# A change to a kernel

A Trainium2 kernel in raw Bass. Each change is traced through the code before it is run; then its result is given, and at the end why.

## The inputs

From the reference program:

~~~python
kernel_name = 'mk_cond_seq_d1_seqx_r2_43efc5'
~~~

The reference program's inputs, by name, type and shape:

~~~text
x: float32 [8, 512, 512]
cond_1024: float32 [8, 512]
L0_cond_wq: float32 [512, 512]
L0_cond_wk: float32 [128, 512]
L0_cond_wv: float32 [128, 512]
L0_cond_wo: float32 [512, 512]
L0_cond_w1: float32 [2048, 512]
L0_cond_b1: float32 [2048]
L0_cond_w2: float32 [512, 2048]
L0_cond_b2: float32 [512]
L0_cond_wc: float32 [3072, 512]
L0_cond_bc: float32 [3072]
~~~

## The kernel

This version passes the check below. Parts that the changes do not touch are left out, as marked.

~~~python
import concourse.bass as bass
from concourse import mybir
from contextlib import ExitStack
P = 128
B, N, D = 8, 512, 512
HKV, R, HD = 4, 4, 32
DFF = 2048
TT = N // P
KD = D // P
NJ = DFF // P
RING = 3
WEIGHTS_AHEAD = 2
NC = 4 * KD
SH1, SC1, SH2, SC2 = (i * KD for i in range(4))
EPS = 1e-5
# ... lines 16 to 23 stand in the diff
    (0, 1): ("", "", "VT", ""),
    (0, 2): ("T1", "T2", "", ""),
    (0, 3): ("", "T3", "Ka", ""),
    (1, 0): ("Kb", "", "Kc", "Kd O0abc"),
    (1, 1): ("O0d", "", "O1a", "O1b"),
    (1, 2): ("", "O1c", "O1d Q0ab", "Q0c"),
    (1, 3): ("Q0d", "", "O2a", ""),
    (2, 0): ("O2b", "O2c", "", "O2d"),
    (2, 1): ("", "", "O3a", "O3b"),
    (2, 2): ("O3c", "O3d Q1a", "", ""),
    (2, 3): ("", "Q1b", "Q1c", "Q1d"),
    (3, 0): ("", "Q2a", "Q2b", "Q2c"),
    (3, 1): ("", "", "Q2d", "Va"),
    (3, 2): ("", "Vb", "Vc", ""),
    (3, 3): ("", "Vd", "", ""),
}
LAST_FILL = {
# ... lines 41 to 43 left out
    (0, 3): ("", "", "T0", ""),
# ... lines 45 to 79 left out
def parts_of(token):
# ... lines 81 to 83 left out
    return name, ["abcd".index(c) for c in token[len(name):]]
def fill(n, has_last, has_next):
    if n < 0 or n >= BEATS:
        return []
    slot, r = divmod(n, R)
    found = [parts_of(token) for token in (FILL if has_next else LAST_FILL)[divmod(slot, TT)][r].split()]
    return [(name, quarters) for name, quarters in found if has_last or name[0] != "O"]
def ended(n, has_last, has_next):
# ... lines 92 to 102 stand in the diff
class Units:
    def __init__(self, order, base):
        self.at = {name: i for i, name in enumerate(order)}
        self.order, self.base = order, base
# ... lines 107 to 110 left out
    def taken(self, name):
        who = TAKER[name[0]]
        mine = [n for n in self.order if TAKER[n[0]] == who]
        return self.base[who] + (mine.index(name) + 1)
    def after(self):
        return {k: self.base[k] + n for k, n in sizes(self.order).items()}
def sizes(order):
    return {"all": len(order), "act": sum(TAKER[n[0]] == "act" for n in order),
            "dve": sum(TAKER[n[0]] == "dve" for n in order)}
# ... lines 120 to 146 left out
def layer_kernel(nc, x, cond, wq, wk, wv, wo, w1, b1, w2, b2, wc, bc, out):
# ... lines 148 to 153 left out
    def as_f32(ap):
        return ap.bitcast(f32)
    with ExitStack() as ctx:
        def sb(stack, name, shape, dt=f32):
            return stack.enter_context(nc.sbuf_tensor(name, shape, dt))
        def ps(stack, name, shape, dt=f32):
            return stack.enter_context(nc.psum_tensor(name, shape, dt))
        def sem(name):
            return ctx.enter_context(nc.semaphore(name))
# ... lines 163 to 176 left out
        gate_now = sb(ctx, "gate_now", [P, D])
        gated = [sb(ctx, f"gated{i}", [P, D]) for i in range(2)]
        x1_stored = sem("x1_stored")
        w_loaded = [sem(f"w_ring{i}") for i in range(RING)]
        def load_weights(sp, j):
            sp.dma_start(as_f32(spare[j % RING][0][:, :]), w1[j * P:j * P + P, :]).then_inc(w_loaded[j % RING], 16)
# ... lines 183 to 186 left out
        with attn_ctx:
# ... lines 188 to 191 left out
            first, store_x1, banks_taken, banks_count = attention(
                nc, f32, f32r, ALU, ACT, AX, sb, ps, sem, as_f32, seq_dram, ident, cond_cols, bias_cols, neg_half, norm_bufs,
                norm_sems, spare, resid, gate_now, gated, x1_stored, load_weights, wk_t, wv_t, x, cond, wq, wk, wv, wo,
                b1, wc, bc, x1_dram, gate_dram)
        second, turn_weights, weights_high, weights_low = mlp(nc, f32, f32r, ALU, ACT, sb, ps, sem, as_f32, seq_dram, ident, cond_cols, bias_cols, neg_half, norm_bufs,
                     spare, resid, gate_now, gated, store_x1, x1_stored, banks_taken, banks_count, w_loaded, load_weights, b2, x1_dram, gate_dram, out)
        with nc.Block() as block:
            @block.sync
            def _(sp):
# ... lines 201 to 203 left out
            def _(pool):
# ... lines 205 to 207 left out
            def _(act):
# ... lines 209 to 211 left out
            def _(dve):
# ... lines 213 to 215 left out
            def _(pe):
                first[4](pe, turn_weights)
                second[4](pe)
def attention(nc, f32, f32r, ALU, ACT, AX, sb, ps, sem, as_f32, seq_dram, ident, cond_cols, bias_cols, neg_half, norm_bufs,
              norm_sems, spare, resid, gate_now, gated, x1_stored, load_weights, wk_t, wv_t, x, cond, wq, wk, wv, wo,
              b1, wc, bc, x1_dram, gate_dram):
    xa, stats, mean_var, var_eps, rstd, shift_col, cond_now, h = norm_bufs
    x_loaded, stats_done, moments_done, eps_added, rstd_ready, shift_ready, normed = norm_sems
    with ExitStack() as st:
        k_part, q_part = spare[0], spare[1:]
        scaled_mean = sb(st, "scaled_mean", [P, TT])
        v_full = sb(st, "v_full", [P, N])
        v = sb(st, "v", [P, TT, P])
        k_stack = sb(st, "k_stack", [P, HKV, N], f32r)
        q_stack = sb(st, "q_stack", [P, HKV, R, N], f32r)
        neg_max = sb(st, "neg_max", [P, 2, ROWS])
        max_row = [sb(st, f"max_row{i}", [ROWS, P], f32r) for i in range(2)]
        probs = [sb(st, f"probs{i}", [P, R, N]) for i in range(TT)]
        probs_sum = sb(st, "probs_sum", [P, R, N])
        ones = sb(st, "ones", [P, HD])
        inverse = sb(st, "inverse", [P, N])
        attn_raw = sb(st, "attn_raw", [P, N])
        attn = [sb(st, f"attn{i}", [P, HKV + 1, N], f32r) for i in range(2)]
        key_bank = [ps(st, f"key_bank{i}", [P, N]) for i in range(2)]
        row_bank = [ps(st, f"row_bank{i}", [P, N]) for i in range(2)]
# ... lines 241 to 247 stand in the diff
        c_row = silu_row = v_full[0:B, :]
        raw = {"c0": probs[0][:, :, :], "c1": probs[1][:, :, :], "q": probs[2][:, :, :], "c2": probs[3][:, :, :],
# ... lines 250 to 263 stand in the diff
        cond_copied = sem("cond_copied")
        modulated, h_hi, k_hi, q_hi = sem("modulated"), sem("h_hi"), sem("k_hi"), sem("q_hi")
        k_stacked = [sem(f"k_stacked{g}") for g in range(HKV)]
        q_stacked = [[sem(f"q_stacked{i}{r}") for r in range(R)] for i in range(2)]
# ... lines 268 to 275 left out
        cond_bank, small_bank = sum_bank, pv_bank
        SILU_AT, B1_AT = len(TURNED) * KD * B, len(TURNED) * KD * B + KD * B
        proj_ready = sem("proj_ready")
        proj_taken = {"act": sem("proj_taken_act"), "dve": sem("proj_taken_dve")}
        ident_zero, ident_ready, half_ready = sem("ident_zero"), sem("ident_ready"), sem("half_ready")
# ... lines 281 to 290 stand in the diff
            return w_banks[u % RAW if u < EARLY else u % 2]
        def w_back(u):
            return max([p for p in range(u) if w_bank(p) is w_bank(u)], default=None)
# ... lines 294 to 303 stand in the diff
        STACKED = 3 * 16
        def group_no(b, g):
            return b * HKV + g
        def attn_at(i, b, g):
            if b == B - 1:
                return wq_t[i][:, g, :]
            return attn[i][:, HKV if b % 2 == 1 and g == 0 else g, :]
        def gpsimd_last(g, u):
            sums = [(g * GROUP + (kt + 1) * R, "sum", kt) for kt in range(1, adds_in(B - 1) + 1)]
            ends = [(n + 2, "resid", int(name[1])) for n in range(BEATS) for name in ended(n, True, False) if name[0] == "O"]
            return sorted(sums + [e for e in ends if e[0] // GROUP == g or (g == HKV - 1 and e[0] >= BEATS)])
        def adds_in(b):
            return TT - 2 if b == B - 1 else TT - 1
# ... lines 317 to 322 left out
        def exps_no(b, g, kt):
            return b * (HKV * TT * R) + (g * TT + kt) * R
# ... lines 325 to 344 left out
        def on_sync(sp):
            def load_x(src, b):
                sp.dma_start(xa[:, :, :], seq_dram(src, b)).then_inc(x_loaded, 16)
            def load_resid(b):
                if b > 0:
                    sp.wait_ge(x1_stored, b * 16)
                sp.dma_start(gate_now[:, :], gate_dram[bass.ds(b, 1), 0, :].partition_broadcast(P)
                             .rearrange("p a d -> p (a d)")).then_inc(gate_loaded, 16)
                sp.dma_start(resid[:, :, :], seq_dram(x, b)).then_inc(resid_loaded, 16)
            def stack_k(g):
                for row, part in ((0, 0), (1, 0), (2, 1)):
                    sp.dma_start(as_f32(k_stack[HD * row:HD * row + HD, g, :]),
                                 as_f32(k_part[part][HD * g:HD * g + HD, :])).then_inc(k_stacked[g], 16)
            def stack_q(u, g):
                sp.wait_ge(proj_taken["dve"], u.taken(f"Q{g}"))
                for r in range(R):
                    for row, part in ((0, 0), (1, 1), (2, 0)):
                        sp.dma_start(as_f32(q_stack[HD * row:HD * row + HD, g, r, :]),
                                     as_f32(q_part[g % 2][part][HD * r:HD * r + HD, :])).then_inc(q_stacked[g % 2][r], 16)
            def stack_max(b, g):
                sp.wait_ge(row_taken, row_no(b, g, ROWS) + 1)
                for part in range(2):
                    row = as_f32(q_stack[STACK + part:STACK + part + 1, g, :, :])
                    sp.dma_start(row.rearrange("o r n -> o (r n)"), as_f32(max_row[part][:, :])).then_inc(max_stacked, 16)
            def load_raw(name, w):
# ... lines 370 to 382 stand in the diff
                load_x(x, 0)
                load_raw("k", wk)
# ... lines 385 to 400 stand in the diff
                sp.wait_ge(proj_taken["dve"], u.taken("K"))
                stack_k(0)
                stack_q(u, 0)
                stack_k(1)
                stack_q(u, 1)
                stack_max(0, 0)
                stack_k(2)
                sp.wait_ge(part_biased, 6)
# ... lines 409 to 415 stand in the diff
                    sp.wait_ge(keys_scored, exps_no(b, 0, 0))
                stack_k(3)
                stack_q(seq_units(b - 1, b > 1, True) if has_last else before_units(), 2)
                stack_max(b, 1)
# ... lines 420 to 423 left out
                if has_next:
                    sp.wait_ge(proj_ready, u.ready("T3"))
# ... lines 426 to 454 left out
            for b in range(1, B - 2):
                sequence(b, True, True)
            sequence(B - 2, True, True, is_second_last=True)
            sequence(B - 1, True, False)
            after(B - 1)
        def on_gpsimd(pool):
# ... lines 461 to 465 left out
            def add_probs(b, g, kt):
                pool.wait_ge(exp_done, exps_no(b, g, kt) + R)
                if kt > 1:
                    pool.wait_ge(added, adds_no(b, g) + (kt - 1))
                first_in = probs[0] if kt == 1 else probs_sum
                nc.gpsimd.tensor_tensor(probs_sum[:, :, :], first_in[:, :, :], probs[kt][:, :, :],
                                        ALU.add).then_inc(added, 1)
            def add_resid(b, tt, u):
# ... lines 474 to 476 left out
                nc.gpsimd.tensor_tensor(resid[:, tt, :], resid[:, tt, :], gated[tt % 2][:, :],
                                        ALU.add).then_inc(x1_added, 1)
            def before():
                nc.gpsimd.memset(ident[:, :], 0.0).then_inc(ident_zero, 1)
# ... lines 481 to 487 stand in the diff
                pool.wait_ge(consts_ready, 1)
                nc.gpsimd.memset(ones[:, :], 1.0).then_inc(consts_ready, 1)
                rstd_of(0)
                rstd_of(1)
            def sequence(b, has_last, has_next):
                u = seq_units(b, has_last, has_next)
                for g in range(HKV):
                    if has_last or g > 0:
                        pool.wait_ge(sums_ready, group_no(b, g))
                    if not has_next:
                        for _, what, i in gpsimd_last(g, u):
# ... lines 499 to 514 left out
        def on_scalar(act, weights_high):
            def copy_cond(b):
                half = slice(0, 2 * KD) if b < B else slice(2 * KD, NC)
# ... lines 518 to 521 left out
                nc.scalar.activation(cond_now[:, half], cond_cols[:, b % B, half], ACT.Copy).then_inc(cond_copied, 1)
            def add_eps(b):
                act.wait_ge(moments_done, b * TT + TT)
                nc.scalar.activation(var_eps[:, :], mean_var[:, :, 1], ACT.Copy, bias=EPS).then_inc(eps_added, 1)
            def shift_of(b):
                act.wait_ge(mean_scaled, b + 1)
                nc.scalar.activation(shift_col[:, :], scaled_mean[:, :], ACT.Copy, scale=-1.0).then_inc(shift_ready, 1)
# ... lines 529 to 541 left out
            def h_high(b, u, kt):
                act.wait_ge(modulated, b * KD + (kt + 1))
                nc.scalar.activation(h[0][:, kt, :], proj_bank[u.bank(f"T{kt}")][:, :], ACT.Copy).then_inc(h_hi, 1)
            def k_high(b, u, is_first=False):
# ... lines 546 to 548 left out
                nc.scalar.activation(k_part[0][:, :], proj_bank[u.bank("K")][:, :], ACT.Copy).then_inc(k_hi, 1)
# ... lines 550 to 556 left out
            def take_v(u):
                act.wait_ge(proj_ready, u.ready("V"))
                nc.scalar.activation(v_full[:, :], proj_bank[u.bank("V")][:, :], ACT.Copy).then_inc(proj_taken["act"], 1)
            def take_vt(b, u, has_last):
# ... lines 561 to 563 left out
                nc.scalar.activation(v[:, :, :].rearrange("p t n -> p (t n)"), proj_bank[u.bank("VT")][:, :],
                                     ACT.Copy).then_inc(proj_taken["act"], 1)
            def max_high(b, g, is_first=False):
# ... lines 567 to 570 left out
                nc.scalar.activation(max_row[0][:, :], row_bank[g % 2][0:ROWS, 0:P], ACT.Copy).then_inc(max_hi, 1)
            def exp(b, g, kt, r, has_last):
                if r == 0 and (has_last or g > 0):
                    act.wait_ge(pv_done, tile_no(b, g, kt) - (TT - 1))
                    last = (b, g - 1) if g > 0 else (b - 1, HKV - 1)
                    if kt <= adds_in(last[0]):
                        act.wait_ge(added, adds_no(*last) + max(kt, 1))
# ... lines 578 to 580 left out
                nc.scalar.activation(probs[kt][:, r, :], key_bank[r % 2][:, :], ACT.Exp).then_inc(exp_done, 1)
            def copy_pv(b, g, is_first=False):
# ... lines 583 to 585 left out
                nc.scalar.activation(attn_raw[:, :], pv_bank[:, :], ACT.Copy).then_inc(pv_copied, 1)
            def log_sums(b, g, is_first=False):
# ... lines 588 to 591 left out
                nc.scalar.activation(inverse[:, :], sum_bank[:, :], ACT.Ln).then_inc(log_done, 1)
            def invert(b, g):
                act.wait_ge(log_done, group_no(b, g) + 1)
                nc.scalar.activation(inverse[:, :], inverse[:, :], ACT.Exp, scale=-1.0).then_inc(inverse_ready, 1)
            def attn_high(b, g):
                act.wait_ge(attn_scaled, group_no(b, g) + 1)
                nc.scalar.activation(attn_at(0, b, g), sum_bank[:, :], ACT.Copy).then_inc(attn_hi, 1)
            def silu():
                act.wait_ge(c_loaded, 16)
# ... lines 601 to 614 stand in the diff
                for token in FRONT:
                    name = token if token[0] in "WMBXNSrstCb" else parts_of(token)[0]
# ... lines 617 to 622 stand in the diff
                        add_eps(int(token[1]))
                    elif token[0] == "N":
                        shift_of(int(token[1]))
                        for tt in range(TT):
# ... lines 627 to 629 left out
                    elif token[0] == "T":
                        if token == "T0":
# ... lines 632 to 640 left out
            def beat(b, n, u, has_last, has_next):
                g, (kt, r) = n // GROUP, divmod(n % GROUP, R)
# ... lines 643 to 694 left out
        def on_vector(dve, weights_low):
# ... lines 696 to 702 left out
            def h_low(b, kt, u):
                dve.wait_ge(h_hi, b * KD + (kt + 1))
                nc.vector.tensor_tensor(h[1][:, kt, :], proj_bank[u.bank(f"T{kt}")][:, :], as_f32(h[0][:, kt, :]),
                                        ALU.subtract).then_inc(proj_taken["dve"], 1)
            def k_low(b, u):
                dve.wait_ge(k_hi, b + 1)
                nc.vector.tensor_tensor(k_part[1][:, :], proj_bank[u.bank("K")][:, :], as_f32(k_part[0][:, :]),
                                        ALU.subtract).then_inc(proj_taken["dve"], 1)
            def q_low(b, g, u):
                dve.wait_ge(q_hi, group_no(b, g) + 1)
                nc.vector.scalar_tensor_tensor(out=q_part[g % 2][1][:, :], in0=proj_bank[u.bank(f"Q{g}")][:, :],
                                               scalar=SCORE_SCALE, in1=as_f32(q_part[g % 2][0][:, :]),
                                               op0=ALU.mult, op1=ALU.subtract).then_inc(proj_taken["dve"], 1)
# ... lines 716 to 719 left out
            def max_low(b, g):
                dve.wait_ge(max_hi, group_no(b, g) + 1)
                nc.vector.tensor_tensor(max_row[1][:, :], row_bank[g % 2][0:ROWS, 0:P],
                                        as_f32(max_row[0][:, :]), ALU.subtract).then_inc(row_taken, 1)
            def refine(b, g):
                dve.wait_ge(inverse_ready, group_no(b, g) + 1)
                nc.vector.tensor_tensor(sum_bank[:, :], sum_bank[:, :], inverse[:, :], ALU.mult).then_inc(sums_taken, 1)
            def reciprocal(b, g):
                dve.wait_ge(sums_taken, group_no(b, g) + 1)
                nc.vector.scalar_tensor_tensor(out=sum_bank[:, :], in0=sum_bank[:, :], scalar=2.0, in1=inverse[:, :],
                                               op0=ALU.subtract, op1=ALU.mult).then_inc(refined_done, 1)
            def divide(b, g):
# ... lines 732 to 734 left out
                nc.vector.scalar_tensor_tensor(out=sum_bank[:, :], in0=attn_raw[:, :], scalar=-1.0, in1=sum_bank[:, :],
                                               op0=ALU.mult, op1=ALU.mult).then_inc(attn_scaled, 1)
            def add_probs(b, g, kt):
# ... lines 738 to 741 left out
                dve.wait_ge(exp_done, exps_no(b, g, kt) + R)
                first_in = probs[0] if kt == 1 else probs_sum
                nc.vector.tensor_tensor(probs_sum[:, :, :], first_in[:, :, :], probs[kt][:, :, :],
                                        ALU.add).then_inc(added, 1)
            def attn_low(b, g):
                dve.wait_ge(attn_hi, group_no(b, g) + 1)
                nc.vector.tensor_tensor(attn_at(1, b, g), sum_bank[:, :], as_f32(attn_at(0, b, g)),
                                        ALU.subtract).then_inc(attn_split, 1)
            def gate(b, tt, u, bank=None):
                dve.wait_ge(proj_ready, u.ready(f"O{tt}"))
                if tt == 0:
                    dve.wait_ge(gate_loaded, b * 16 + 16)
                if tt >= 2:
# ... lines 755 to 775 stand in the diff
                nc.vector.tensor_scalar(cond_cols[:, :, n * KD:n * KD + KD],
                                        small_bank[:, n * KD * B:(n + 1) * KD * B].rearrange("p (k b) -> p b k", k=KD),
                                        1.0 if i in (1, 4) else 0.0, None, ALU.add).then_inc(cols_taken, 1)
            def before():
                u = before_units()
# ... lines 781 to 789 stand in the diff
                    elif token[0] == "C":
                        take_columns(int(token[1]))
                    elif token[0] == "X":
                        b = int(token[1])
# ... lines 794 to 799 left out
                    elif token == "b1":
                        dve.wait_ge(b1_turned, 1)
                        nc.vector.tensor_copy(bias_cols[:, :], small_bank[:, B1_AT:B1_AT + NJ]).then_inc(b1_taken, 1)
# ... lines 803 to 863 left out
        def on_tensor(pe, turn_weights):
# ... lines 865 to 873 left out
            def part_product(bank, lhs, rhs, tiles):
                for kt in tiles:
                    for i, j in ((0, 0), (0, 1), (1, 0)):
                        last = nc.tensor.matmul(bank, lhs(i, kt), rhs(j, kt), start=(kt == 0 and (i, j) == (0, 0)),
                                                stop=(kt == KD - 1 and (i, j) == (1, 0)))
                if KD - 1 in tiles:
                    last.then_inc(proj_ready, 1)
            def turn_x(b, kt, u):
                bank = room(u, f"T{kt}")
                for tt in range(TT):
                    if kt == 0:
                        pe.wait_ge(normed, b * TT + (tt + 1))
                    last = nc.tensor.transpose(bank[:, tt * P:tt * P + P], xa[:, tt, kt * P:kt * P + P], ident[:, :])
                last.then_inc(proj_ready, 1)
            def turn_v(u, v_taken):
                bank = room(u, "VT")
                pe.wait_ge(proj_taken["act"], v_taken)
                for tt in range(TT):
                    last = nc.tensor.transpose(bank[:, tt * P:tt * P + P], v_full[:, tt * P:tt * P + P], ident[:, :])
                last.then_inc(proj_ready, 1)
# ... lines 894 to 927 left out
            def scores(b, g, kt, r, has_last):
# ... lines 929 to 932 left out
                nc.tensor.matmul(key_bank[r % 2][:, :], k_stack[0:SHIFT, g, kt * P:kt * P + P],
                                 q_stack[0:SHIFT, g, r, :], start=True, stop=True).then_inc(keys_scored, 1)
            def values(b, g, kt, is_first=False):
                pe.wait_ge(exp_done, exps_no(b, g, kt) + R)
                if kt == 0 and not is_first:
                    pe.wait_ge(pv_copied, group_no(b, g))
                for r in range(R):
                    last = nc.tensor.matmul(pv_bank[HD * r:HD * r + HD, :], v[:, kt, g * HD:g * HD + HD],
                                            probs[kt][:, r, :], start=(kt == 0), stop=(kt == TT - 1))
                last.then_inc(pv_done, 1)
            def sums(b, g, is_first=False):
# ... lines 944 to 946 left out
                summed = [probs_sum] + ([probs[TT - 1]] if adds_in(b) < TT - 1 else [])
                if len(summed) > 1:
                    pe.wait_ge(exp_done, exps_no(b, g, TT - 1) + R)
                for i, tile in enumerate(summed):
                    for r in range(R):
                        last = nc.tensor.matmul(sum_bank[HD * r:HD * r + HD, :], ones[:, :], tile[:, r, :],
                                                start=(i == 0), stop=(i == len(summed) - 1))
                last.then_inc(sums_ready, 1)
            def turn_silu():
                pe.wait_ge(ident_ready, 1)
                pe.wait_ge(silu_done, 1)
                for kt in range(KD):
                    last = nc.tensor.transpose(small_bank[:, SILU_AT + kt * B:SILU_AT + kt * B + B],
                                               silu_row[:, kt * P:kt * P + P], ident[0:B, 0:B])
                last.then_inc(silu_turned, 1)
# ... lines 962 to 986 stand in the diff
                pe.wait_ge(part_biased, i + 1)
# ... lines 988 to 994 stand in the diff
                last.then_inc(cols_turned, 1)
            def before():
                u = before_units()
                for token in FRONT:
                    if token == "S":
                        turn_silu()
                    elif token[0] == "W":
                        turn_weight(token)
                    elif token[0] == "M":
                        multiply(token)
                    elif token[0] == "C":
                        turn_columns(int(token[1]))
# ... lines 1007 to 1013 stand in the diff
                        pe.wait_ge(cols_taken, len(TURNED))
                        nc.tensor.transpose(small_bank[:, B1_AT:B1_AT + NJ], b1_rows[:, :],
                                            ident[0:NJ, 0:NJ]).then_inc(b1_turned, 1)
# ... lines 1017 to 1033 left out
                pe.wait_ge(part_biased, 6)
# ... lines 1035 to 1087 left out
def mlp(nc, f32, f32r, ALU, ACT, sb, ps, sem, as_f32, seq_dram, ident, cond_cols, bias_cols, neg_half, norm_bufs,
        spare, resid, gate_now, gated, store_x1, x1_stored, banks_taken, banks_count, w_loaded, load_weights, b2, x1_dram, gate_dram, out):
    xb, stats, mean_var, var_eps, rstd, shift_col, cond_now, h = norm_bufs
    with ExitStack() as st:
# ... lines 1092 to 1105 left out
        w_turned, w_hi, w_split = sem("w_turned2"), sem("w_hi2"), sem("w_split2")
# ... lines 1107 to 1117 left out
        def weights_high(act, j):
            act.wait_ge(w_turned, 2 * j + 1)
            nc.scalar.activation(w1_t[0][:, :, j * P:j * P + P], turn_bank(j, 0)[:, :].rearrange("p (k n) -> p k n", k=KD),
                                 ACT.Copy).then_inc(w_hi, 1)
            act.wait_ge(w_turned, 2 * j + 2)
            nc.scalar.activation(w2_t[0][:, j, :], turn_bank(j, 1)[:, :], ACT.Copy).then_inc(w_hi, 1)
        def weights_low(dve, j):
            dve.wait_ge(w_hi, 2 * j + 1)
            nc.vector.tensor_tensor(w1_t[1][:, :, j * P:j * P + P], turn_bank(j, 0)[:, :].rearrange("p (k n) -> p k n", k=KD),
                                    as_f32(w1_t[0][:, :, j * P:j * P + P]), ALU.subtract).then_inc(w_split, 1)
            dve.wait_ge(w_hi, 2 * j + 2)
            nc.vector.tensor_tensor(w2_t[1][:, j, :], turn_bank(j, 1)[:, :], as_f32(w2_t[0][:, j, :]),
                                    ALU.subtract).then_inc(w_split, 1)
        def turn_weights(pe, j):
            pe.wait_ge(w_loaded[j % RING], 32 * (j // RING) + 32)
            if j > 0:
                pe.wait_ge(w_split, 2 * j - 1)
            for kt in range(KD):
                last = nc.tensor.transpose(turn_bank(j, 0)[:, kt * P:kt * P + P], w1_in[j % RING][:, kt * P:kt * P + P], ident[:, :])
            last.then_inc(w_turned, 1)
            if j > 0:
                pe.wait_ge(w_split, 2 * j)
            for o in range(KD):
                last = nc.tensor.transpose(turn_bank(j, 1)[:, o * P:o * P + P], w2_in[j % RING][:, o * P:o * P + P], ident[:, :])
            last.then_inc(w_turned, 1)
        def on_sync(sp):
            def body(b, is_first, has_next):
                if is_first:
# ... lines 1146 to 1152 left out
                    sp.wait_ge(x1_stored, B * 16)
# ... lines 1154 to 1157 left out
                sp.dma_start(gate_now[:, :], gate_dram[bass.ds(b, 1), 1, :].partition_broadcast(P).rearrange("p a d -> p (a d)")).then_inc(gate_loaded, 16)
# ... lines 1159 to 1161 left out
            def load_ring(j):
                sp.wait_ge(w_turned, 2 * (j - RING) + 2)
# ... lines 1164 to 1179 left out
        def on_gpsimd(pool):
# ... lines 1181 to 1183 left out
            def bias_resid(b, is_first):
# ... lines 1185 to 1189 left out
                nc.gpsimd.tensor_tensor(gated_b2[:, :], b2_rows[:, :], gate_now[:, :], ALU.mult).then_inc(b2_gated, 1)
                pool.wait_ge(b2_gated, b + 1)
                pool.wait_ge(resid_loaded, b * 16 + 16)
                for tt in range(TT):
                    nc.gpsimd.tensor_tensor(resid[:, tt, :], resid[:, tt, :], gated_b2[:, :], ALU.add).then_inc(resid_biased, 1)
            def body(b, is_first, has_next):
# ... lines 1196 to 1198 left out
                for tt in range(TT if has_next else POOL_TILES):
# ... lines 1200 to 1202 left out
                    nc.gpsimd.tensor_tensor(y[:, tt, :], y[:, tt, :], resid[:, tt, :], ALU.add).then_inc(y_added, 1)
            sequences(pool, body)
        def on_scalar(act):
# ... lines 1206 to 1217 left out
            def h_high(b, kt):
# ... lines 1219 to 1221 left out
                nc.scalar.activation(h[0][:, kt, :], turn[kt % 2][:, :], ACT.Copy).then_inc(h_hi, 1)
# ... lines 1223 to 1226 left out
            def hidden_high(b, j, is_first):
# ... lines 1228 to 1232 left out
                nc.scalar.activation(hidden[j % 2][0][:, :], up[j % 2][:, :], ACT.Copy).then_inc(hid_hi, 1)
# ... lines 1234 to 1252 left out
        def on_vector(dve):
# ... lines 1254 to 1258 left out
            def next_moments(b):
# ... lines 1260 to 1262 left out
                nc.vector.tensor_scalar(var_eps[:, :], mean_var[:, :, 1], EPS, None, ALU.add).then_inc(eps_added, 1)
# ... lines 1264 to 1310 left out
        def on_tensor(pe):
            PASSES = ((0, 0), (0, 1), (1, 0))
            def turn_next_x(b, kt, is_first):
# ... lines 1314 to 1319 left out
                for tt in range(TT):
                    if kt == 0:
                        pe.wait_ge(normed, b * TT + (tt + 1))
                    last = nc.tensor.transpose(turn[kt % 2][:, tt * P:tt * P + P], xb[:, tt, kt * P:kt * P + P], ident[:, :])
                last.then_inc(turned, 1)
            def up_product(b, j, is_first):
# ... lines 1326 to 1331 left out
                for kt in range(KD):
                    if j == 0 and not is_first:
                        pe.wait_ge(h_split, b * KD - KD + (kt + 1))
                    for n, (i, k) in enumerate(PASSES):
                        last = nc.tensor.matmul(up[j % 2][:, :], w1_t[i][:, kt, j * P:j * P + P], h[k][:, kt, :],
                                                start=(kt == 0 and n == 0), stop=(kt == KD - 1 and n == 2))
                last.then_inc(up_ready, 1)
            def down_product(b, j, is_first):
# ... lines 1340 to 1342 left out
                for tt in range(TT):
                    if j == 0 and not is_first:
                        pe.wait_ge(acc_taken, b * TT - TT + (tt + 1))
                    for n, (i, k) in enumerate(PASSES):
                        last = nc.tensor.matmul(acc[tt][:, :], hidden[j % 2][i][:, tt * P:tt * P + P], w2_t[k][:, j, :],
# ... lines 1348 to 1382 left out
~~~

## The check

Each version is built for the chip and then run in the instruction-level simulator with its race detector on. The run must end, and the outputs must be finite and agree with the reference within bounds. A version can fail by a data race, a semaphore race, a deadlock, NaN or inf, wrong values, a read of memory that it has not written, or a refusal by the build. The simulator fills memory that was never written with NaN and refuses most reads of bytes that still belong to an earlier tile.

## Change 1, to the kernel above

~~~diff
--- before.py
+++ after.py
@@ -16,8 +16,7 @@
 SCORE_SCALE = 1.0 / float(HD) ** 0.5
 STACK = 3 * HD
 SHIFT = STACK + 2
-LOW_ROW = 32
-SILU = LOW_ROW + B
+ODD_ROW = 32
 BEATS = HKV * TT * R
 FILL = {
     (0, 0): ("Q3a", "Q3b", "Q3c", "Q3d T0"),
@@ -92,11 +91,10 @@
     return [name for name, quarters in fill(n, has_last, has_next)
             if name == "VT" or name[0] == "T" or KD - 1 in quarters]
 FRONT = """
-S Wc0.0 Wc0.1 Wc0.2 Mc0.0 Wc0.3 Wc1.0 Wc1.1 Mc0.1 Mc0.2 Mc0.3 B0 X0 Wk.0 Wc1.2 C0 Mc1.0 Wc1.3 Mc1.1 Wq.0 Wq.3 Mc1.2
-Mc1.3 B1 N0 Wq.1 Wq.2 C1 Wc2.0 Wc2.1 Wv.0 T0 Mc2.0 Wc2.2 Wo.1 T1 Mc2.1 T2 Wc2.3 Mc2.2 Wc3.0 T3 Wo.2 Wo.0 Ka Mc2.3 B2 Kb
-Kc Kd Q0a Q0b Q0c Q0d Wc3.1 Mc3.0 Wc3.2 Wc3.3 Wo.3 Mc3.1 Mc3.2 Mc3.3 B3 r0 r1 Wc4.0 Q1a r2 r3 Wc4.1 Mc4.0 r4 C3 r5 Wc4.2
-Q1b r6 Wc4.3 Q1c r7 r8 Wc5.0 Mc4.1 Mc4.2 Mc4.3 r9 r10 B4 Q1d Va Wc5.1 Mc5.0 r11 r12 Vb r13 Mc5.1 r14 C4 r15 Wc5.2 b1
-Wc5.3 Vc t s0 Vd Mc5.2 X1 Q2a Mc5.3 s1 Q2b Q2c B5 s2 Q2d N1 s3 s4
+S Wc0.0 Wc0.1 Wc0.2 Wc0.3 Wc1.0 Wc1.1 Mc0.1 Mc0.3 B0 X0 Wk.0 Wc1.2 C0 Wc1.3 Mc1.1 Wq.0 Wq.3 Mc1.3 B1 N0 Wq.1 Wq.2 C1
+Wc2.0 Wc2.1 Wv.0 T0 Wc2.2 Wo.1 T1 Mc2.1 T2 Wc2.3 Wc3.0 T3 Wo.2 Wo.0 Ka Mc2.3 B2 Kb Kc Kd Q0a Q0b Q0c Q0d Wc3.1 Wc3.2
+Wc3.3 Wo.3 Mc3.1 Mc3.3 B3 r0 r1 Wc4.0 Q1a r2 r3 Wc4.1 r4 C3 r5 Wc4.2 Q1b r6 Wc4.3 Q1c r7 r8 Wc5.0 Mc4.1 Mc4.3 r9 r10 B4
+Q1d Va Wc5.1 r11 r12 Vb r13 Mc5.1 r14 C4 r15 Wc5.2 b1 Wc5.3 Vc t s0 Vd X1 Q2a Mc5.3 s1 Q2b Q2c B5 s2 Q2d N1 s3 s4
 """.split()
 FRONT += [f"s{i}" for i in range(5, 16)]
 RAW, EARLY = 4, 22
@@ -241,7 +239,8 @@
         proj_bank = [ps(st, f"proj_bank{i}", [P, N]) for i in range(2)]
         pv_bank = ps(st, "pv_bank", [P, N])
         sum_bank = ps(st, "sum_bank", [P, N])
-        silu_both = sb(st, "silu_both", [P, KD, SILU], f32r)
+        silu_cols = sb(st, "silu_cols", [P, KD, B])
+        cond_w = [sb(st, f"cond_w{i}", [P, D]) for i in range(3)]
         b1_rows = sb(st, "b1_rows", [NJ, P])
         wq_t = [sb(st, f"wq_t{i}", [P, KD, D], f32r) for i in range(2)]
         wo_t = [sb(st, f"wo_t{i}", [P, KD, D], f32r) for i in range(2)]
@@ -250,14 +249,14 @@
                "o": probs[0][:, :, :], "c3": probs_sum[:, :, :], "c4": resid[:, :, :], "c5": probs[1][:, :, :],
                "k": as_f32(spare[2][0][:, :]).rearrange("p (o d) -> p o d", o=1),
                "v": as_f32(spare[2][1][:, :]).rearrange("p (o d) -> p o d", o=1)}
-        wc_t = [[q_stack[:, 3, 0, :], q_stack[:, 3, 3, :]], [q_stack[:, 3, 1, :], q_stack[:, 2, 2, :]],
-                [q_stack[:, 3, 2, :], q_stack[:, 2, 3, :]]]
-        cond_rows = [t[0:B, :] for t in (gate_now[:, :], v[:, :, :].rearrange("p t n -> p (t n)"), gated[0][:, :], inverse[:, :],
-                                      attn_raw[:, :], gated[1][:, :])]
+        early = [v[:, :, :].rearrange("p t n -> p (t n)"), attn_raw[:, :], v_full[:, :]] + [t[:, :] for t in cond_w]
+        late = [probs[2][:, r, :] for r in range(R)] + [t[:, :] for t in cond_w[:2]]
+        cond_rows = [t[0:B, :] for t in (gate_now[:, :], inverse[:, :], gated[0][:, :], gate_now[:, :], inverse[:, :], gated[1][:, :])]
         w_dst = {"q": wq_t, "k": wk_t, "v": wv_t, "o": wo_t}
         weights = [t[1:].split(".") for t in FRONT if t[0] == "W"]
         weights = [(which, int(kt)) for which, kt in weights]
         products = [u for u, (which, _) in enumerate(weights) if which[0] == "c"]
+        split = [u for u, (which, _) in enumerate(weights) if which[0] != "c"]
         TURNED = [0, 1, 3, 4]
         row_ready, row_taken = sem("row_ready"), sem("row_taken")
         consts_ready = sem("consts_ready")
@@ -281,10 +280,9 @@
         c_loaded, b1_loaded = sem("c_loaded"), sem("b1_loaded")
         bias_loaded = [sem(f"bias_loaded{i}") for i in range(6)]
         raw_loaded = {n: sem(f"raw_loaded_{n}") for n in raw}
-        silu_zero, silu_done, silu_turned, silu_hi, silu_split = (sem("silu_zero"), sem("silu_done"), sem("silu_turned"),
-                                                                  sem("silu_hi"), sem("silu_split"))
-        w_turned, w_hi, w_split, multiplied = sem("w_turned"), sem("w_hi"), sem("w_split"), sem("multiplied")
-        high_added, part_biased = sem("high_added"), sem("part_biased")
+        silu_done, silu_turned, silu_taken = sem("silu_done"), sem("silu_turned"), sem("silu_taken")
+        w_turned, w_hi, w_split, w_copied, multiplied = sem("w_turned"), sem("w_hi"), sem("w_split"), sem("w_copied"), sem("multiplied")
+        even_added, part_biased = sem("even_added"), sem("part_biased")
         cols_turned, cols_taken, b1_turned, b1_taken = sem("cols_turned"), sem("cols_taken"), sem("b1_turned"), sem("b1_taken")
         gates_stored = sem("gates_stored")
         def w_bank(u):
@@ -294,10 +292,15 @@
         def w_of(token):
             which, kt = token[1:].split(".")
             return weights.index((which, int(kt)))
+        def cond_tile(n):
+            return (early if n < 3 * KD else late)[n % len(early)]
+        def cond_tile_back(n):
+            return max([p for p in range(n) if cond_tile(p) is cond_tile(n)], default=None)
+        def weights_taken(eng, upto):
+            eng.wait_ge(w_copied, sum(u < upto for u in products))
+            eng.wait_ge(w_split, sum(u < upto for u in split))
         def unit_dst(u, half):
             which, kt = weights[u]
-            if which[0] == "c":
-                return wc_t[products.index(u) % 3][half]
             if which in "qo":
                 return w_dst[which][half][:, kt, :]
             return w_dst[which][half][:, :, :].rearrange("p k n -> p (k n)")
@@ -370,13 +373,17 @@
                 sp.dma_start(raw[name], w.rearrange("(o p) i -> p o i", p=P)).then_inc(raw_loaded[name], 16)
             def load_part(i):
                 load_raw(f"c{i}", wc[D * i:D * i + D, :])
+            def load_first_part():
+                for i in range(2):
+                    cols = slice(i * D // 2, i * D // 2 + D // 2)
+                    sp.dma_start(raw["c0"][:, :, cols], wc[0:D, cols].rearrange("(o p) i -> p o i", p=P)).then_inc(raw_loaded["c0"], 16)
             def load_bias(i):
                 sp.dma_start(cond_rows[i], bc[D * i:D * i + D].rearrange("(a d) -> a d", a=1).partition_broadcast(B)
                              .rearrange("p a d -> p (a d)")).then_inc(bias_loaded[i], 16)
             def before():
                 u = before_units()
                 sp.dma_start(c_row, cond).then_inc(c_loaded, 16)
-                load_part(0)
+                load_first_part()
                 load_bias(0)
                 load_bias(1)
                 load_part(1)
@@ -385,16 +392,18 @@
                 load_raw("v", wv)
                 load_raw("q", wq)
                 load_part(2)
+                load_bias(2)
+                load_bias(5)
                 sp.wait_ge(w_turned, w_of("Wc0.3") + 1)
                 load_raw("o", wo)
-                load_bias(2)
                 load_part(3)
+                load_part(4)
+                sp.wait_ge(cols_turned, 1)
                 load_bias(3)
-                load_part(4)
-                load_bias(4)
                 sp.wait_ge(w_turned, w_of("Wc1.3") + 1)
                 load_part(5)
-                load_bias(5)
+                sp.wait_ge(cols_turned, 2)
+                load_bias(4)
                 sp.dma_start(b1_rows[:, :], b1.rearrange("(j p) -> j p", p=P)).then_inc(b1_loaded, 16)
                 sp.wait_ge(proj_ready, u.ready("T3"))
                 load_x(x, 1)
@@ -409,7 +418,7 @@
                 for i, part in enumerate((2, 5)):
                     sp.dma_start(gate_dram[:, i, :], cond_rows[part]).then_inc(gates_stored, 16)
                 sp.wait_ge(gates_stored, 32)
-                sp.wait_ge(multiplied, len(products))
+                sp.wait_ge(multiplied, len(products) // 2)
             def sequence(b, has_last, has_next, is_second_last=False):
                 u = seq_units(b, has_last, has_next)
                 if has_last:
@@ -481,7 +490,6 @@
                 pool.wait_ge(ident_zero, 1)
                 nc.gpsimd.affine_select(out=ident[:, :], in_=ident[:, :], compare_op=ALU.not_equal, fill=1.0,
                                         base=0, pattern=[[-1, P]], channel_multiplier=1).then_inc(ident_ready, 1)
-                nc.gpsimd.memset(as_f32(silu_both[:, :, :]), 0.0).then_inc(silu_zero, 1)
                 nc.gpsimd.memset(neg_half[:, :], -0.5).then_inc(half_ready, 1)
                 pool.wait_ge(half_ready, 1)
                 nc.gpsimd.memset(as_f32(k_stack[STACK:SHIFT, :, :]), 1.0).then_inc(consts_ready, 1)
@@ -601,14 +609,18 @@
                 nc.scalar.activation(silu_row, c_row, ACT.Silu).then_inc(silu_done, 1)
                 nc.scalar.preload_act_table_set("natural_log_exp_and_others")
                 act.wait_ge(silu_turned, 1)
-                act.wait_ge(silu_zero, 1)
-                nc.scalar.activation(silu_both[:, :, 0:B], small_bank[:, SILU_AT:SILU_AT + KD * B]
-                                     .rearrange("p (k b) -> p k b", k=KD), ACT.Copy).then_inc(silu_hi, 1)
+                nc.scalar.activation(silu_cols[:, :, :], small_bank[:, SILU_AT:SILU_AT + KD * B]
+                                     .rearrange("p (k b) -> p k b", k=KD), ACT.Copy).then_inc(silu_taken, 1)
+            def copy_weight(token):
+                u = w_of(token)
+                n = products.index(u)
+                act.wait_ge(w_turned, u + 1)
+                if cond_tile_back(n) is not None:
+                    act.wait_ge(multiplied, cond_tile_back(n) // 2 + 1)
+                nc.scalar.activation(cond_tile(n), w_bank(u)[:, :], ACT.Copy).then_inc(w_copied, 1)
             def weight_high(token):
                 u = w_of(token)
                 act.wait_ge(w_turned, u + 1)
-                if u in products and products.index(u) >= 3:
-                    act.wait_ge(multiplied, products.index(u) - 2)
                 nc.scalar.activation(unit_dst(u, 0), w_bank(u)[:, :], ACT.Copy).then_inc(w_hi, 1)
             def before():
                 u = before_units()
@@ -617,6 +629,8 @@
                     ends = token[0] in "KQV" and KD - 1 in parts_of(token)[1]
                     if token == "S":
                         silu()
+                    elif token[:2] == "Wc":
+                        copy_weight(token)
                     elif token[0] == "W":
                         weight_high(token)
                     elif token[0] == "X":
@@ -755,21 +769,16 @@
                     dve.wait_ge(x1_added, b * TT + (tt - 1))
                 nc.vector.tensor_tensor(gated[tt % 2][:, :], (bank or proj_bank[u.bank(f"O{tt}")])[:, :], gate_now[:, :],
                                         ALU.mult).then_inc(proj_taken["dve"], 1)
-            def silu_low():
-                dve.wait_ge(silu_hi, 1)
-                nc.vector.tensor_tensor(silu_both[:, :, LOW_ROW:SILU], small_bank[:, SILU_AT:SILU_AT + KD * B]
-                                        .rearrange("p (k b) -> p k b", k=KD), as_f32(silu_both[:, :, 0:B]),
-                                        ALU.subtract).then_inc(silu_split, 1)
             def weight_low(token):
                 u = w_of(token)
-                dve.wait_ge(w_hi, u + 1)
+                dve.wait_ge(w_hi, split.index(u) + 1)
                 nc.vector.tensor_tensor(unit_dst(u, 1), w_bank(u)[:, :], as_f32(unit_dst(u, 0)), ALU.subtract).then_inc(w_split, 1)
             def add_bias(i):
-                dve.wait_ge(multiplied, i * KD + KD)
+                dve.wait_ge(multiplied, i * KD // 2 + KD // 2)
                 dve.wait_ge(bias_loaded[i], 16)
-                nc.vector.tensor_tensor(cond_rows[i], cond_bank[0:B, :], cond_rows[i], ALU.add).then_inc(high_added, 1)
-                dve.wait_ge(high_added, i + 1)
-                nc.vector.tensor_tensor(cond_rows[i], cond_bank[LOW_ROW:SILU, :], cond_rows[i], ALU.add).then_inc(part_biased, 1)
+                nc.vector.tensor_tensor(cond_rows[i], cond_bank[0:B, :], cond_rows[i], ALU.add).then_inc(even_added, 1)
+                dve.wait_ge(even_added, i + 1)
+                nc.vector.tensor_tensor(cond_rows[i], cond_bank[ODD_ROW:ODD_ROW + B, :], cond_rows[i], ALU.add).then_inc(part_biased, 1)
             def take_columns(i):
                 n = TURNED.index(i)
                 dve.wait_ge(cols_turned, n + 1)
@@ -781,9 +790,7 @@
                 for token in FRONT:
                     name = token if token[0] in "WMBXNSrstCb" else parts_of(token)[0]
                     ends = token[0] in "KQV" and KD - 1 in parts_of(token)[1]
-                    if token == "S":
-                        silu_low()
-                    elif token[0] == "W":
+                    if token[0] == "W" and token[1] != "c":
                         weight_low(token)
                     elif token[0] == "B":
                         add_bias(int(token[1]))
@@ -962,25 +969,26 @@
             def turn_weight(token):
                 u = w_of(token)
                 which, kt = weights[u]
-                pe.wait_ge(raw_loaded[which], 16)
-                if w_back(u) is not None:
-                    pe.wait_ge(w_split, w_back(u) + 1)
+                pe.wait_ge(raw_loaded[which], 32 if which == "c0" and kt >= KD // 2 else 16)
+                if w_back(u) in products:
+                    pe.wait_ge(w_copied, products.index(w_back(u)) + 1)
+                elif w_back(u) is not None:
+                    pe.wait_ge(w_split, split.index(w_back(u)) + 1)
                 for i in range(KD):
                     src = raw[which][:, 0, i * P:i * P + P] if which in "kv" else raw[which][:, i, kt * P:kt * P + P]
                     last = nc.tensor.transpose(w_bank(u)[:, i * P:i * P + P], src, ident[:, :])
                 last.then_inc(w_turned, 1)
             def multiply(token):
-                u = w_of("W" + token[1:])
-                n = products.index(u)
-                i, kt = divmod(n, KD)
-                pe.wait_ge(w_split, u + 1)
+                n = products.index(w_of("W" + token[1:])) // 2
+                i, half = divmod(n, KD // 2)
+                pe.wait_ge(w_copied, 2 * n + 2)
                 if n == 0:
-                    pe.wait_ge(silu_split, 1)
-                if kt == 0 and i > 0:
+                    pe.wait_ge(silu_taken, 1)
+                if half == 0 and i > 0:
                     pe.wait_ge(part_biased, i)
-                for half in range(2):
-                    last = nc.tensor.matmul(cond_bank[0:SILU, :], silu_both[:, kt, :], wc_t[n % 3][half],
-                                            start=(kt == 0 and half == 0), stop=(kt == KD - 1 and half == 1))
+                for row, kt in ((0, 2 * half), (ODD_ROW, 2 * half + 1)):
+                    last = nc.tensor.matmul(cond_bank[row:row + B, :], silu_cols[:, kt, :], cond_tile(i * KD + kt),
+                                            start=(half == 0), stop=(half == 1))
                 last.then_inc(multiplied, 1)
             def turn_columns(i):
                 n = TURNED.index(i)
@@ -988,7 +996,7 @@
                 if n > 0:
                     pe.wait_ge(cols_taken, n)
                 else:
-                    pe.wait_ge(silu_split, 1)
+                    pe.wait_ge(silu_taken, 1)
                 for kt in range(KD):
                     last = nc.tensor.transpose(small_bank[:, (n * KD + kt) * B:(n * KD + kt + 1) * B],
                                                cond_rows[i][:, kt * P:kt * P + P], ident[0:B, 0:B])
@@ -1007,7 +1015,7 @@
                     elif token[0] == "r":
                         if token == "r0":
                             pe.wait_ge(consts_ready, 2)
-                            pe.wait_ge(w_split, EARLY)
+                            weights_taken(pe, EARLY)
                         rows(0, 0, int(token[1:]))
                     elif token == "b1":
                         pe.wait_ge(b1_loaded, 16)
~~~

### Trace

1. The diff, hunk by hunk.
 - `LOW_ROW`, `SILU` become `ODD_ROW = 32`.
 - `FRONT` keeps only odd `Mc` tokens.
 - `silu_both` goes; `silu_cols` [P,4,8] and three `cond_w` [P,512] arrive.
 - `wc_t` goes; `early`/`late` tile lists appear, and `cond_rows` reuses `gate_now` and `inverse`.
 - Semaphores: `silu_taken`, `w_copied`, `even_added` arrive; the `silu_zero/hi/split` set goes.
 - New helpers: `cond_tile`, `cond_tile_back`, `weights_taken`.
 - `load_first_part` splits c0 into two DMAs on `raw_loaded["c0"]`; the bias loads are reordered.
 - The final `multiplied` wait is halved; the memset of `silu_both` goes.
 - ACT gains `copy_weight`; DVE loses `silu_low`; `weight_low` and `add_bias` recount.
 - PE: `turn_weight`, `multiply`, `turn_columns` and the `r0` wait change.

2. Counts after the `FRONT` change. 24 `Wc` units remain in `products`; `Mc0.1` gives n = 1//2 = 0, `Mc2.1` gives 9//2 = 4, `Mc5.3` gives 23//2 = 11. `pe.wait_ge(w_copied, 2 * n + 2)` asks 2, 10, 24. `Mc5.3` follows `Wc5.3` in `FRONT`, so each wait can be met. `add_bias(i)` waits 2i+2 and the final wait is 12 = 24//2. Counts agree.

3. Split counts. The first 22 `W` tokens end at `Wo.0`, so `weights_taken(pe, EARLY)` divides the same 22 units between `w_copied` and `w_split`. `weight_low` waits `split.index(u) + 1` on `w_hi`, which only `weight_high` now increments. This matches.

4. Two-row product. `for row, kt in ((0, 2 * half), (ODD_ROW, 2 * half + 1))` writes partitions 0-7 and 32-39 of `cond_bank` with `start=(half == 0)`. Does the second start clear the first group's bits? The Trainium skill's PSUM page makes the zero region bank × written quadrant; rows 0 and 32 lie in different quadrants, so the groups are independent. Half 1 then adds kt 2 and 3 on the same quadrants. The operands are f32 on both sides: `silu_cols`, `v`, `attn_raw`, `v_full`, `cond_w` and `probs` all are. Output starts of 0 and 32 are legal column positions.

5. Who writes `silu_cols` first? ACT writes all [P,4,8] from `small_bank` after `silu_turned`, and the first product waits `silu_taken`. No zero padding is needed now, since each matmul takes exactly eight columns, so removing the memset is harmless.

6. Tile reuse. n = 2 goes to `v_full`, whose rows 0-7 hold `silu_row`. `turn_silu` reads them on PE before `Wc0.2`, and `copy_weight` waits `w_turned`, incremented later on PE, where matmuls complete in program order. n = 6 goes to `v`, back 0, wait `multiplied` ≥ 1. n = 8 goes to `v_full`, back 2, wait 2, which is `Mc0.3`. These close.

7. `late` is a second list, and `cond_w[:2]` is sliced anew there. With `is`, n = 16 (`late[4]`) does not recognise tile 9 (`early[3]`), so `cond_tile_back(16)` is None. Is the old tile still being read? Tile 9 is read by `Mc2.1` and tile 10 by `Mc2.3`; both precede `Wc4.0` on PE, and the copy waits the `w_turned` of `Wc4.0`. In-order PE completion covers it. n = 12..15 write `probs[2]`, the raw "q"; every `Wq` transpose precedes `Wc3.0` on PE, so the same wait covers it. n = 18 has back 12 and waits 7, i.e. `Mc3.1`.

8. Bias rows. `load_bias(3)` overwrites `gate_now` after `cols_turned` ≥ 1, incremented after `turn_columns(0)` reads it; `load_bias(4)` overwrites `inverse` after 2. Parts 0 and 1 are not stored as gates, so nothing else printed reads them. `load_part(5)` keeps its `Wc1.3` wait. The `cols_turned` waits on sync depend on C0 and C1, whose parts 0 and 1 and biases were queued earlier, so no cycle shows.

9. Space. Growth is 6144 + 128 − 640 = 5632 bytes per partition. The named attention tensors come to about 151.4 kB and the outer ones, by their apparent shapes, about 60.8 kB, against about 208 KiB. That is tight, but some declarations are left out, so the total cannot be settled; the printed lines do not show an overflow.

10. `load_first_part`. The lines are `for i in range(2)` with `sp.dma_start(raw["c0"][:, :, cols], ...).then_inc(raw_loaded["c0"], 16)`. i = 0 moves columns 0-255, i = 1 columns 256-511. There is no wait between them, so both are in flight on one semaphore, which can reach 32.

11. The reader: `pe.wait_ge(raw_loaded[which], 32 if which == "c0" and kt >= KD // 2 else 16)`. For `Wc0.0` and `Wc0.1` the threshold is 16; they read columns 0-127 and 128-255, all from the first DMA. Does 16 prove the first DMA landed? The DMA page of the Trainium skill says that a DMA's sixteen increments come from engines finishing independently, that completion is not FIFO per issuing engine, and that with two DMAs sharing a semaphore the later one's early completions can fill the count. So ten increments of the first and six of the second satisfy ≥ 16 with columns 0-255 partly missing. Thresholds of 32 (kt = 2, 3) are sound, since only the full total meets them.

12. Does another wait order it? Before `Wc0.0`, PE runs `turn_silu`, waiting `ident_ready` and `silu_done`; `silu_done` follows `c_loaded`, a different DMA. Nothing printed waits for the first half alone. Two printed multi-DMA uses elsewhere, `gates_stored` 32 and `w_loaded` at 32 per round, wait for the whole total.

13. Weighing. The ambiguous 16-wait is the first weight wait on PE, it exists on every schedule, and it is a wait that different increments can meet. A data race on the c0 columns is its consequence, and the tight space is an unproved rival. The forecast is that the race detector reports the semaphore `raw_loaded["c0"]` first.

Verdict before the run: it fails with a semaphore race (chance of passing: 8 in 100).

### Result

The version failed with a semaphore race.

~~~text
SemaphoreRace: PE (I-6160) waits for semaphore $164 raw_loaded_c0 >= 16, which can be met by SP (I-53) (incremented it to 16) and also by SP (I-54) (incremented it to 32): on hardware the wait may pass after either.
~~~

## Trying a fix

Step 11 found this: PE's wait for `raw_loaded_c0` >= 16 is the one before `Wc0.0`, and SP (I-53) and SP (I-54) are the two DMAs of `load_first_part`. Each half needs its own semaphore, which keeps the split load and the early start.

~~~diff
--- before.py
+++ after.py
@@ -281,4 +281,5 @@
         bias_loaded = [sem(f"bias_loaded{i}") for i in range(6)]
         raw_loaded = {n: sem(f"raw_loaded_{n}") for n in raw}
+        c0_loaded = [raw_loaded["c0"], sem("c0_rest_loaded")]
         silu_done, silu_turned, silu_taken = sem("silu_done"), sem("silu_turned"), sem("silu_taken")
         w_turned, w_hi, w_split, w_copied, multiplied = sem("w_turned"), sem("w_hi"), sem("w_split"), sem("w_copied"), sem("multiplied")
@@ -377,5 +378,5 @@
                 for i in range(2):
                     cols = slice(i * D // 2, i * D // 2 + D // 2)
-                    sp.dma_start(raw["c0"][:, :, cols], wc[0:D, cols].rearrange("(o p) i -> p o i", p=P)).then_inc(raw_loaded["c0"], 16)
+                    sp.dma_start(raw["c0"][:, :, cols], wc[0:D, cols].rearrange("(o p) i -> p o i", p=P)).then_inc(c0_loaded[i], 16)
             def load_bias(i):
                 sp.dma_start(cond_rows[i], bc[D * i:D * i + D].rearrange("(a d) -> a d", a=1).partition_broadcast(B)
@@ -970,5 +971,5 @@
                 u = w_of(token)
                 which, kt = weights[u]
-                pe.wait_ge(raw_loaded[which], 32 if which == "c0" and kt >= KD // 2 else 16)
+                pe.wait_ge(c0_loaded[kt // (KD // 2)] if which == "c0" else raw_loaded[which], 16)
                 if w_back(u) in products:
                     pe.wait_ge(w_copied, products.index(w_back(u)) + 1)
~~~

Each semaphore now has one DMA and one target of 16; kt 0 and 1 read the first half, kt 2 and 3 the second. The change dropped one semaphore on balance, so the new one restores the earlier count. The `o` load still follows all four `c0` transposes. What remains is the tight space and left-out waits on `w_split`, whose counts changed; the build having reached the race detector makes a space overflow unlikely. Chance of passing: 84 in 100.

The patched version passed the check.

The run confirms that with one semaphore per half the race is gone, and nothing hidden behind it appeared; the patched version was not run on a chip. The patch cures the fault and adds no extra order: the split load and the early transposes stay, and nothing is given up. The forecast's doubt about left-out waits on `w_split` came to nothing in the check. The printed lines show no other place to mend.

## Why change 1 failed

The rule is in the message, and the Trainium skill's DMA page supports it: where nothing orders the increments of two DMAs on one semaphore, a count that can be reached without all of them does not prove that a given DMA has landed. Here the increments of the second DMA are ordered neither after PE's wait nor after those of the first. Before the change one DMA loaded the whole part, so 16 was the full total.

By that page the fault is real on a chip: PE may transpose columns that have not arrived. Not run on a chip.

The trace in hindsight. The forecast was right. Step 11 decided it, on the two DMAs set out in step 10, and step 12 showed that no other printed wait orders the first half. Recounted against the code: 22 weight units up to `Wo.0`, the `multiply` waits 2, 10 and 24, a final count of 12, tile 16 falling on `cond_w[0]` last used by tile 9, and growth of 5632 bytes.

Step 9 rested on left-out declarations for its total. The patched version keeps the same tensors and passes, so that doubt is settled, as are the tile reuse of steps 6 and 7 and the bias reloads of step 8, for the check.

To carry over. When several DMAs add to one semaphore, as when one load is split to let a reader start early, check whether they do so with no wait between them: a threshold below the full total then does not prove that any particular DMA has landed.
